# A change to a kernel

A Trainium2 kernel in Tile. Each change is traced through the code before it is run; then its result is given, and at the end why.

## The kernel

This version passes the check below. Parts that the changes do not touch are left out, as marked.

~~~python
from contextlib import ExitStack
import numpy as np
import concourse.bass as bass
import concourse.tile as tile
from concourse import mybir
from concourse._compat import with_exitstack
from concourse.masks import make_identity
F32 = mybir.dt.float32
BF16 = mybir.dt.bfloat16
I32 = mybir.dt.int32
U32 = mybir.dt.uint32
AF = mybir.ActivationFunctionType
ALU = mybir.AluOpType
AX = mybir.AxisListType
PSUM = bass.MemoryType.PSUM
DRAM = bass.MemoryType.DRAM
SP = mybir.EngineType.SP
P = 128
D = 256
KC = D // P
SEG = 512
TT = SEG // P
E = 64
F = 64
TOPK = 4
EPS = 1e-5
H = 16
HD = D // H
HPB = P // HD
GR = 32
NG = P // GR
CH = 128
CAP = 40.0
QS = 256
def bc(ap, axis, n):
    a = ap.unsqueeze(axis)
    shape = list(a.shape)
    shape[axis] = n
    return a.to_broadcast(shape)
def track(steps, lo, hi):
    return [(lo + (hi - lo) * n / len(steps), step) for n, step in enumerate(steps)]
def merge(*tracks):
    for _, step in sorted((s for t in tracks for s in t), key=lambda s: s[0]):
        step()
@with_exitstack
def hybrid_kernel(ctx: ExitStack, tc: tile.TileContext, a: dict, out: bass.AP):
    nc = tc.nc
    B, T, _ = a["x"].shape
    N = B * T
    NSEG = N // SEG
    SPB = T // SEG
    NS = a["swd"].shape[0] // P
    NPAGE = (N * TOPK + E * (P - 1)) // P
    NPAIR = (NPAGE + 1) // 2
    USUAL = [(max(E + 2 + 10 * i, (i + 1) * SEG * TOPK // P + E // 2 + 6) + 1) // 2 for i in range(NSEG)]
    def seg_dram(t, i):
        b, s = divmod(i, SPB)
        return t[b, s * SEG : (s + 1) * SEG, :].rearrange("(t p) d -> p t d", p=P)
    const = ctx.enter_context(tc.tile_pool(name="const", bufs=1))
    dram = ctx.enter_context(tc.tile_pool(name="dram", bufs=1, space=DRAM))
    psum = ctx.enter_context(tc.tile_pool(name="psum", bufs=3, space=PSUM))
    def bank(tag, name, shape=None):
        return psum.tile(shape or [P, SEG], F32, tag=tag, bufs=dict(A=4, B=3, C=1)[tag], name=name)
    ident = const.tile([P, P], F32, name="ident")
    make_identity(nc, ident)
    eps_t = const.tile([P, 1], F32, name="eps_t")
    nc.vector.memset(eps_t, EPS)
    xs = [const.tile([P, TT, D], F32, name=f"x{i}") for i in range(NSEG)]
    nc.sync.dma_start(out=xs[0], in_=seg_dram(a["x"], 0))
    ones = const.tile([P, P], BF16, name="ones")
    nc.vector.memset(ones, 1.0)
    upper = const.tile([P, P], BF16, name="upper")
# ... lines 73 to 76 left out
    experts_i = const.tile([P, E], I32, name="experts_i")
    nc.gpsimd.iota(experts_i, pattern=[[1, E]], base=0, channel_multiplier=0)
    experts = const.tile([P, E], F32, name="experts")
    nc.vector.tensor_copy(out=experts, in_=experts_i)
    none = const.tile([P, E], F32, name="none")
    nc.vector.memset(none, 0.0)
    none_b = const.tile([P, E], BF16, name="none_b")
    nc.vector.memset(none_b, 0.0)
    first_row = const.tile([P, P], BF16, name="first_row")
    nc.gpsimd.memset(first_row, 0.0)
    nc.gpsimd.memset(first_row[0:1, :], 1.0)
    pages_i = const.tile([P, 2], I32, name="pages_i")
    nc.gpsimd.iota(pages_i, pattern=[[1, 2]], base=0, channel_multiplier=2)
    pages = const.tile([P, 2], F32, name="pages")
    nc.vector.tensor_copy(out=pages, in_=pages_i)
    usual = const.tile([P, NSEG], F32, name="usual")
    for i in range(NSEG):
        nc.gpsimd.memset(usual[:, i : i + 1], 2.0 * USUAL[i])
    wr_sb = const.tile([P, KC, E], F32, name="wr_sb")
    rbias = const.tile([P, E], F32, name="rbias")
    WD = KC * 2 * F
    wx = dram.tile([E, P, WD + P], F32, name="wx")
    sent = dram.tile([NPAIR * P, 2, D], F32, name="sent")
    made = dram.tile([NPAIR * P, 2, D], F32, name="made")
    rows_sent = sent.rearrange("r j d -> (r j) d")
    rows_made = made.rearrange("r j d -> (r j) d")
    def pairs_until(i):
        return min(NPAIR, (((i + 1) * SEG * TOPK + E * (P - 1)) // P + 1) // 2)
    PACE, LAG = 2, 7.0
    big = ctx.enter_context(tc.tile_pool(name="big", bufs=1))
    def wide(n, name):
        return big.tile([P, 4 * D], F32, tag=f"wide{n}", name=name)
    def load_router():
        nc.sync.dma_start(out=wr_sb, in_=a["router_w"].rearrange("(k p) f -> p k f", p=P))
        nc.sync.dma_start(out=rbias, in_=a["router_bias"].partition_broadcast(P))
    def load_shared(what, place=wide):
        got = []
        for n, w in enumerate(("swg", "swu", "swd")):
            t = place(n, f"{what}{w}").rearrange("p (k f) -> p k f", f=a[w].shape[1])
            nc.sync.dma_start(out=t, in_=a[w].rearrange("(k p) f -> p k f", p=P))
            got.append(t)
        return got
    def clear_pages(zeros, lo, hi):
        nc.sync.dma_start(
            out=sent[lo * P : hi * P].rearrange("(c p) j d -> p c (j d)", p=P),
            in_=bc(zeros, 1, hi - lo),
        )
# ... lines 124 to 136 left out
    W, Z = 2 * CH, CH - 1
    tab = dram.tile([P, H, W], F32, name="tab")
    def layernorm(pool, tiles, i, rows=None):
        n = len(tiles)
        mv = pool.tile([P, n, 2], F32, tag="ln_mv", name=f"mv_{i}")
        for t, xt in enumerate(tiles):
            st = pool.tile([P, 6], F32, tag="ln_st", name=f"st_{i}_{t}")
            nc.vector.bn_stats(out=st, in_=xt)
            nc.vector.bn_aggr(out=mv[:, t, :], in_=st)
        rstd = pool.tile([P, n], F32, tag="ln_rstd", name=f"rstd_{i}")
        nc.scalar.activation(out=rstd, in_=mv[:, :, 1], func=AF.Sqrt, bias=eps_t)
        nc.vector.reciprocal(out=rstd, in_=rstd)
        off = pool.tile([P, n], F32, tag="ln_off", name=f"off_{i}")
        nc.vector.scalar_tensor_tensor(
            out=off, in0=mv[:, :, 0], scalar=-1.0, in1=rstd, op0=ALU.mult, op1=ALU.mult
        )
        where, bufs = rows or (pool, 2)
        xn = where.tile([P, n, D], F32, tag="ln_xn", bufs=bufs, name=f"xn_{i}")
        for t, xt in enumerate(tiles):
            nc.scalar.activation(
                out=xn[:, t, :], in_=xt, func=AF.Identity, scale=rstd[:, t : t + 1],
                bias=off[:, t : t + 1],
            )
        return xn
    def transposed(xn, n, xnT, i):
        for k in range(KC):
            tp = bank("B", f"tp_{i}_{k}", [P, n * P])
            for t in range(n):
                nc.tensor.transpose(
                    tp[:, t * P : (t + 1) * P], xn[:, t, k * P : (k + 1) * P], ident
                )
            nc.any.tensor_copy(out=xnT[:, k, :], in_=tp)
    class Ffn:
        def __init__(self, name, pool, keep, deep):
            self.name, self.pool, self.keep = name, pool, keep
            self.deep = deep
            self.xnT, self.pick, self.turned, self.weights = {}, {}, None, None
            self.rows = (pool, 2)
            self.end, self.room = none, None
            self.upto = self.keep.tile([P, NSEG, E], F32, tag="upto", bufs=1, name=f"upto_{name}")
        def route(self, i):
            pool, nm = self.pool, f"{self.name}{i}"
            st = {}
            def norm():
                st["xn"] = layernorm(pool, [xs[i][:, t, :] for t in range(TT)], nm, self.rows)
                self.xnT[i] = self.turned(i)
                transposed(st["xn"], TT, self.xnT[i], nm)
            def logits():
                xnT = self.xnT[i]
                lp = bank("B", f"lp_{nm}", [P, TT, E])
                for t in range(TT):
                    for k in range(KC):
                        nc.tensor.matmul(
                            lp[:, t, :], lhsT=xnT[:, k, t * P : (t + 1) * P], rhs=wr_sb[:, k, :],
                            start=(k == 0), stop=(k == KC - 1),
                        )
                lg = pool.tile([P, TT, E], F32, tag="lg", name=f"lg_{nm}")
                nc.scalar.copy(out=lg, in_=lp)
                st["lg"] = lg
            def pick():
                lg = st["lg"]
                sel = pool.tile([P, TT, E], F32, tag="sel", bufs=1, name=f"sel_{nm}")
                nc.vector.tensor_add(out=sel, in0=lg, in1=bc(rbias, 1, TT))
                m8 = pool.tile([P, TT, 8], F32, tag="m8", name=f"m8_{nm}")
                ix = pool.tile([P, TT, 8], U32, tag="ix", name=f"ix_{nm}")
# ... lines 202 to 204 left out
                ixf = pool.tile([P, TT, TOPK], F32, tag="ixf", name=f"ixf_{nm}")
                nc.vector.tensor_copy(out=ixf, in_=ix[:, :, :TOPK])
                oh = pool.tile([P, TT, TOPK, E], BF16, tag="oh", bufs=1, name=f"oh_{nm}")
# ... lines 208 to 212 left out
            def rank():
                rk = bank("B", f"rk_{nm}", [P, TT + 1, E])
                sums = pool.tile([P, TT, TOPK - 1, E], BF16, tag="tmp", bufs=1, name=f"sums_{nm}")
# ... lines 216 to 223 left out
                for t in range(TT):
                    terms.append((rk[:, t + 1 :, :], ones, bc(picked[:, t, :], 1, TT - t)))
                room = bc(self.room if i else none_b, 1, TT + 1)
                nc.tensor.matmul(rk, lhsT=first_row, rhs=room, start=True, stop=False)
                for n, (o, l, r) in enumerate(terms):
                    nc.tensor.matmul(o, lhsT=l, rhs=r, start=False, stop=n + 1 == len(terms))
                st["rk"] = rk
            def place():
                rk, end = st["rk"], self.end
                total = rk[:, TT, :]
                def small(n, dt=F32):
                    return pool.tile([P, E], dt, tag=f"bk_{n}", bufs=1, name=f"{n}_{nm}")
                count = small("count", I32)
                nc.vector.tensor_scalar_add(out=count, in0=total, scalar1=float(P - 1))
                nc.vector.tensor_scalar(
                    out=count, in0=count, scalar1=P.bit_length() - 1, scalar2=None,
                    op0=ALU.logical_shift_right,
                )
# ... lines 242 to 244 left out
                nc.vector.tensor_tensor_scan(
                    out=upto, data0=none, data1=new,
                    initial=self.upto[:, i - 1, E - 1 : E] if i else 0.0, op0=ALU.add, op1=ALU.add,
                )
                nc.vector.tensor_sub(out=jump, in0=upto, in1=new)
# ... lines 250 to 252 left out
                pos, far = (
                    pool.tile([P, TT, E], F32, tag=n, bufs=b, name=f"{n}_{nm}")
# ... lines 255 to 262 left out
                if i + 1 < NSEG:
# ... lines 264 to 269 left out
                    self.end = pool.tile([P, E], F32, tag="bk_end", name=f"end_{nm}")
                    nc.vector.tensor_add(out=self.end, in0=end, in1=more)
                    self.room = pool.tile([P, E], BF16, tag="bk_room", name=f"room_{nm}")
# ... lines 273 to 278 left out
            def of_picked(oh, v, what):
                tmp = pool.tile([P, TT, TOPK, E], F32, tag="tmp", bufs=1, name=f"{what}t_{nm}")
                nc.vector.tensor_mul(out=tmp, in0=oh, in1=bc(v, 2, TOPK))
                got = self.keep.tile([P, TT * TOPK], F32, tag=what, name=f"{what}_{nm}")
                nc.vector.tensor_reduce(
                    out=got, in_=tmp.rearrange("p t k e -> p (t k) e"), axis=AX.X, op=ALU.add
                )
                return got
            def weigh():
                row = of_picked(st["oh"], st["pos"], "row")
                to, sl, pg = (
                    self.keep.tile([P, TT * TOPK], U32, tag=n, bufs=b, name=f"{n}_{nm}")
                    for n, b in (("to", None), ("to_sl", 2), ("to_pg", 2))
                )
                nc.vector.tensor_copy(out=to, in_=row)
# ... lines 294 to 304 left out
                )
                nc.vector.tensor_tensor(out=to, in0=to, in1=sl, op=ALU.bitwise_or)
                nc.vector.tensor_tensor(out=to, in0=to, in1=pg, op=ALU.bitwise_or)
                st["to"] = to
                w = of_picked(st["oh"], st["lg"], "w")
                wv = w.rearrange("p (t k) -> p t k", k=TOPK)
                mx = pool.tile([P, TT], F32, tag="mx", name=f"mx_{nm}")
                nc.vector.tensor_reduce(out=mx, in_=wv, axis=AX.X, op=ALU.max)
                nc.vector.tensor_sub(out=wv, in0=wv, in1=bc(mx, 2, TOPK))
                nc.scalar.activation(out=w, in_=w, func=AF.Exp)
                sm = pool.tile([P, TT], F32, tag="sm", name=f"sm_{nm}")
                nc.vector.tensor_reduce(out=sm, in_=wv, axis=AX.X, op=ALU.add)
                nc.vector.reciprocal(out=sm, in_=sm)
                nc.vector.tensor_mul(out=wv, in0=wv, in1=bc(sm, 2, TOPK))
                self.pick[i] = dict(to=to, w=w)
            def send(t):
                for k in range(TOPK):
                    c = t * TOPK + k
                    ins = nc.gpsimd.indirect_dma_start(
                        out=rows_sent[: pairs_until(i) * 2 * P, :],
                        out_offset=bass.IndirectOffsetOnAxis(ap=st["to"][:, c : c + 1], axis=0),
                        in_=st["xn"][:, t, :], in_offset=None,
                    )
                    group = f"sends_{self.name}"
                    tc.declare_no_dep(
                        ins.ins, group=group, reason="each token has a row of its own"
                    )
                    tc.add_to_no_dep_group(group, ins.ins)
            return [norm, logits, pick, rank, place, weigh], [lambda t=t: send(t) for t in range(TT)]
        def shared(self, i):
            nm = f"{self.name}{i}"
            st = {}
            def up(c):
                if c == 0:
                    st["h"] = self.pool.tile([P, NS, SEG], F32, tag="sh", bufs=1, name=f"sh_{nm}")
                s = slice(c * P, (c + 1) * P)
                g, u = bank("A", f"g_{nm}_{c}"), bank("A", f"u_{nm}_{c}")
                for ps, w in ((g, self.weights[0]), (u, self.weights[1])):
                    for k in range(KC):
                        nc.tensor.matmul(
                            ps, lhsT=w[:, k, s], rhs=self.xnT[i][:, k, :],
                            start=(k == 0), stop=(k == KC - 1),
                        )
                h = st["h"][:, c, :]
                nc.scalar.activation(out=h, in_=g, func=AF.Silu)
                nc.vector.tensor_mul(out=h, in0=u, in1=h)
            def down(q):
                o = bank("C", f"o_{nm}_{q}", [P, 2, D])
                for t in range(2):
                    s = slice((2 * q + t) * P, (2 * q + t + 1) * P)
                    for c in range(NS):
                        nc.tensor.matmul(
                            o[:, t, :], lhsT=st["h"][:, c, s], rhs=self.weights[2][:, c, :],
                            start=(c == 0), stop=(c == NS - 1),
                        )
                xt = xs[i][:, 2 * q : 2 * q + 2, :]
                nc.vector.tensor_add(out=xt, in0=o, in1=xt)
            return [lambda c=c: up(c) for c in range(NS)] + [
                lambda q=q: down(q) for q in range(TT // 2)
            ]
        def plan(self):
            before = self.pool.tile([P, 2, NSEG * E], F32, tag="tmp", bufs=1, name=f"before_{self.name}")
            nc.vector.tensor_tensor(
                out=before, in0=bc(self.upto.rearrange("p s e -> p (s e)"), 1, 2),
                in1=bc(pages, 2, NSEG * E), op=ALU.is_le,
            )
            taking = self.pool.tile([P, 2], F32, tag="taking", bufs=1, name=f"taking_{self.name}")
            nc.vector.tensor_reduce(out=taking, in_=before, axis=AX.X, op=ALU.add)
            over = self.pool.tile([P, NSEG], F32, tag="over", bufs=1, name=f"over_{self.name}")
            nc.vector.tensor_tensor(out=over, in0=self.upto[:, :, E - 1], in1=usual, op=ALU.is_gt)
            some = self.pool.tile([P, 1], F32, tag="some", bufs=1, name=f"some_{self.name}")
            nc.vector.tensor_reduce(out=some, in_=over, axis=AX.X, op=ALU.add)
            self.over = self.pool.tile([P, 1], I32, tag="n_over", bufs=1, name=f"n_over_{self.name}")
            nc.vector.tensor_copy(out=self.over, in_=some)
            self.owner = self.pool.tile([P, 2], I32, tag="plan", bufs=1, name=f"owner_{self.name}")
            nc.vector.tensor_copy(out=self.owner, in_=taking)
            nc.vector.tensor_scalar(
                out=self.owner, in0=self.owner, scalar1=E - 1, scalar2=None, op0=ALU.bitwise_and
            )
        def in_order(self, arm, until=None):
            if until:
                return arm(until)
            n = nc.values_load(
                self.over[0:1, 0:1], min_val=0, max_val=NSEG,
                skip_runtime_bounds_check_because="plan() counts segments",
            )
            with tc.If(n < 1) as as_usual:
                arm(lambda i: USUAL[i])
            with as_usual.Else():
                arm(pairs_until)
        def routed(self, pool, until):
            st, first, last = {}, until(0), until(NSEG - 1)
            def load(p):
                nm = f"{self.name}{p}"
                _, got = nc.values_load_multi_w_load_instructions(
                    self.owner[p : p + 1, :], engines=[SP], min_val=0, max_val=E - 1,
                    skip_runtime_bounds_check_because="place() counts at most E - 1 experts",
                )
                x = pool.tile([P, 2, D], F32, tag="rx", bufs=self.deep[0], name=f"rx_{nm}")
                w = pool.tile([P, 2, WD + P], F32, tag="rw", bufs=self.deep[0], name=f"rw_{nm}")
                nc.sync.dma_start(out=x, in_=sent[p * P : (p + 1) * P])
                for j, e in enumerate(got):
                    nc.sync.dma_start(
                        out=w[:, j], in_=wx[bass.ds(e, 1)].rearrange("e p c -> p (e c)")
                    )
                st[p] = dict(x=x, w=w)
            def up(p):
                nm, s = f"{self.name}{p}", st[p]
                tp = bank("B", f"rt_{nm}", [P, KC, 2, P])
                for j in range(2):
                    for k in range(KC):
                        nc.tensor.transpose(
                            tp[:, k, j, :], s["x"][:, j, k * P : (k + 1) * P], ident
                        )
                xT = pool.tile([P, KC, 2, P], F32, tag="rxT", bufs=2, name=f"rxT_{nm}")
                nc.vector.tensor_copy(out=xT, in_=tp)
                s["xT"] = xT
            def mid(p):
                nm, s = f"{self.name}{p}", st[p]
                gu = bank("A", f"rg_{nm}", [P, 2, P])
                for j in range(2):
                    for k in range(KC):
                        nc.tensor.matmul(
                            gu[:, j, :], lhsT=s["w"][:, j, k * 2 * F : (k + 1) * 2 * F],
                            rhs=s["xT"][:, k, j, :], start=(k == 0), stop=(k == KC - 1),
                        )
                act = pool.tile([P, 2, P], F32, tag="rs", bufs=2, name=f"rs_{nm}")
                nc.scalar.activation(out=act[F:], in_=gu[:F], func=AF.Silu)
                h = pool.tile([P, 2, P], F32, tag="rh", bufs=2, name=f"rh_{nm}")
                nc.vector.tensor_mul(out=h[:F], in0=gu[F:], in1=act[F:])
                nc.scalar.copy(out=h[F:], in_=h[:F])
                s["h"] = h
            def down(p):
                nm, s = f"{self.name}{p}", st.pop(p)
                y = pool.tile([P, 2, D], F32, tag="ry", bufs=self.deep[1], name=f"ry_{nm}")
                for c in range(2):
                    r = slice(c * F, (c + 1) * F)
                    yp = bank("B", f"rp_{nm}_{c}", [P, 2, P])
                    for j in range(2):
                        nc.tensor.matmul(
                            yp[:, j, :], lhsT=s["h"][r, j, :], rhs=s["w"][r, j, WD:],
                            start=True, stop=True,
                        )
                    copy = nc.vector.tensor_copy if c and p < first else nc.scalar.copy
                    copy(out=y[:, :, c * P : (c + 1) * P], in_=yp)
                nc.scalar.dma_start(out=made[p * P : (p + 1) * P], in_=y)
            def step(p):
                if p < last:
                    load(p)
                for d, f in ((2, up), (3, mid), (4, down)):
                    if 0 <= p - d < last:
                        f(p - d)
            return track([lambda p=p: step(p) for p in range(last + 4)], 0, last + 4)
        def gather(self, i, pool, until):
            nm, s = f"{self.name}{i}", self.pick[i]
            ready = [min(until(NSEG - 1), until(i) + PACE * t) for t in range(TT)]
            got = {}
            def fetch(t):
                y = pool.tile([P, TOPK, D], F32, tag="gy", bufs=self.deep[2], name=f"gy_{nm}_{t}")
                for k in range(TOPK):
                    c = t * TOPK + k
                    nc.gpsimd.indirect_dma_start(
                        out=y[:, k, :], out_offset=None,
                        in_=rows_made[: ready[t] * 2 * P, :],
                        in_offset=bass.IndirectOffsetOnAxis(ap=s["to"][:, c : c + 1], axis=0),
                    )
                got[t] = y
            def add(t):
                for k in range(TOPK):
                    c = t * TOPK + k
                    tc.keep_in_program_order(nc.vector.scalar_tensor_tensor(
                        out=xs[i][:, t, :], in0=got[t][:, k, :], scalar=s["w"][:, c : c + 1],
                        in1=xs[i][:, t, :], op0=ALU.mult, op1=ALU.add,
                    ))
            return [lambda t=t: fetch(t) for t in range(TT)], [lambda t=t: add(t) for t in range(TT)]
        def gathers(self, pool, until):
            out = []
            for i in range(NSEG):
                at = until(i) + 3.5
                fetch, add = self.gather(i, pool, until)
                out += [track(fetch, at, at + PACE * TT), track(add, at + LAG, at + LAG + PACE * TT)]
            return out
    def stage_1(ctx: ExitStack, ffn, pf):
        pa = ctx.enter_context(tc.tile_pool(name="pa", bufs=1))
        rvk = pa.tile([P, KC, 3 * D], F32, name="rvk")
        wout = pa.tile([P, KC, D], F32, name="wout")
        w_t = pa.tile([P, KC], F32, name="w_t")
        u_t = pa.tile([P, KC], F32, name="u_t")
        nc.sync.dma_start(out=rvk, in_=a["W_rvk"].rearrange("(k p) d -> p k d", p=P))
        nc.sync.dma_start(out=w_t, in_=a["time_decay"])
        nc.sync.dma_start(out=u_t, in_=a["time_first"])
        nc.sync.dma_start(out=wout, in_=a["W_out"].rearrange("(k p) d -> p k d", p=P))
        for i in range(1, NSEG):
            nc.sync.dma_start(out=xs[i], in_=seg_dram(a["x"], i))
        load_router()
        ffn.weights = load_shared("f1_")
        zeros = pa.tile([P, 2 * D], F32, name="zeros")
        nc.vector.memset(zeros, 0.0)
        done = 0
        for i in range(NSEG):
            clear_pages(zeros, done, pairs_until(i))
            done = pairs_until(i)
        w_neg = pa.tile([P, KC], F32, name="w_neg")
        nc.scalar.activation(out=w_neg, in_=w_t, func=AF.Exp)
        nc.vector.tensor_scalar_mul(out=w_t, in0=w_neg, scalar1=-1.0)
        u_cap, cap = pa.tile([P, KC], F32, name="u_cap"), pa.tile([P, 1], F32, name="cap")
        nc.vector.tensor_scalar(
            out=u_cap, in0=u_t, scalar1=-1.0, scalar2=CAP, op0=ALU.mult, op1=ALU.add
        )
        nc.vector.memset(cap, CAP)
        carry = {}
        def wkv(i):
            st = {}
            def norm():
                xn = layernorm(pf, [xs[i][:, t, :] for t in range(TT)], f"a{i}")
                st["xnT"] = pa.tile([P, KC, SEG], F32, tag="xnTa", bufs=2, name=f"xnT_a{i}")
                transposed(xn, TT, st["xnT"], f"a{i}")
            def project(hf, what):
                ps = bank("A", f"rvk_{i}_{hf}_{what}")
                lo = what * D + hf * P
                for k in range(KC):
                    nc.tensor.matmul(
                        ps, lhsT=rvk[:, k, lo : lo + P], rhs=st["xnT"][:, k, :],
                        start=(k == 0), stop=(k == KC - 1),
                    )
                return ps
            def work(tag, hf, width=SEG, bufs=2):
                return pa.tile([P, width], F32, tag=tag, bufs=bufs, name=f"{tag}_{i}_{hf}")
            def inputs(hf):
                r, v, k = work("r", hf, bufs=3), work("v", hf, bufs=3), work("k", hf)
                nc.scalar.copy(out=k, in_=project(hf, 2))
                nc.scalar.copy(out=v, in_=project(hf, 1))
                nc.scalar.activation(out=r, in_=project(hf, 0), func=AF.Tanh, scale=0.5)
                st[hf] = dict(r=r, v=v, k=k)
            def start(t, hf, n, first):
                if i % SPB == 0:
                    nc.vector.memset(t[:, 0:1], first)
                else:
                    nc.vector.tensor_copy(out=t[:, 0:1], in_=carry[hf][n][:, SEG:])
                carry.setdefault(hf, {})[n] = t
            def weights(hf):
                s = st[hf]
                k = s["k"]
                o = work("o", hf, SEG + 1, bufs=3)
                start(o, hf, "o", -1e38)
                nc.vector.tensor_tensor_scan(
                    out=o[:, 1:], data0=w_t[:, hf : hf + 1].to_broadcast([P, SEG]), data1=k,
                    initial=o[:, 0:1], op0=ALU.add, op1=ALU.max,
                )
                nc.vector.tensor_sub(out=k, in0=k, in1=o[:, :SEG])
                a2, b2, c = (work(n, hf) for n in ("a2", "b2", "c"))
                nc.scalar.activation(out=a2, in_=k, func=AF.Relu, bias=w_neg[:, hf : hf + 1])
                nc.scalar.activation(
                    out=b2, in_=k, func=AF.Relu, scale=-1.0, bias=w_t[:, hf : hf + 1]
                )
                nc.scalar.activation(
                    out=c, in_=k, func=AF.Relu, scale=-1.0, bias=u_cap[:, hf : hf + 1]
                )
                nc.scalar.activation(out=a2, in_=a2, func=AF.Exp, scale=-1.0)
                nc.scalar.activation(out=b2, in_=b2, func=AF.Exp, scale=-1.0)
                nc.scalar.activation(out=c, in_=c, func=AF.Exp, scale=-1.0, bias=cap)
                s.update(a2=a2, b2=b2, c=c)
            def sums(hf):
                s = st[hf]
                v, a2, b2, c = (s[n] for n in ("v", "a2", "b2", "c"))
                p, q = (work(n, hf, SEG + 1, bufs=3) for n in "pq")
                start(q, hf, "q", 0.0)
                start(p, hf, "p", 0.0)
                nc.vector.tensor_tensor_scan(
                    out=q[:, 1:], data0=a2, data1=b2, initial=q[:, 0:1], op0=ALU.mult, op1=ALU.add
                )
                den, inv = work("den", hf), work("inv", hf)
                nc.vector.tensor_add(out=den, in0=c, in1=q[:, :SEG])
                nc.scalar.activation(out=inv, in_=den, func=AF.Ln)
                nc.scalar.activation(out=inv, in_=inv, func=AF.Exp, scale=-1.0)
                nc.vector.tensor_mul(out=b2, in0=b2, in1=v)
                nc.vector.tensor_tensor_scan(
                    out=p[:, 1:], data0=a2, data1=b2, initial=p[:, 0:1], op0=ALU.mult, op1=ALU.add
                )
                y = pa.tile([P, SEG], F32, tag=f"y{hf}", bufs=2, name=f"y_{i}_{hf}")
                num = a2
                nc.vector.tensor_mul(out=num, in0=c, in1=v)
                nc.vector.tensor_add(out=num, in0=num, in1=p[:, :SEG])
                nc.vector.scalar_tensor_tensor(
                    out=num, in0=s["r"], scalar=1.0, in1=num, op0=ALU.add, op1=ALU.mult
                )
                nc.vector.tensor_mul(out=den, in0=den, in1=inv)
                nc.vector.scalar_tensor_tensor(
                    out=inv, in0=den, scalar=2.0, in1=inv, op0=ALU.subtract, op1=ALU.mult
# ... lines 594 to 598 left out
            def output(h):
                op = bank("B", f"op_{i}_{h}", [P, 2, D])
                for t in range(2):
                    c0 = (2 * h + t) * P
                    for hf in range(KC):
                        nc.tensor.matmul(
                            op[:, t, :], lhsT=st[f"y{hf}"][:, c0 : c0 + P], rhs=wout[:, hf, :],
                            start=(hf == 0), stop=(hf == KC - 1),
                        )
                xt = xs[i][:, 2 * h : 2 * h + 2, :]
                nc.vector.tensor_add(out=xt, in0=op, in1=xt)
            return norm, inputs, weights, sums, output
        g16 = const.tile([H, 1], F32, name="g16")
        nc.sync.dma_start(out=g16, in_=a["gamma"])
        pw16 = pf.tile([H, W], F32, tag="lg", name="pw16")
# ... lines 614 to 625 left out
        tracks = []
        for i in range(NSEG):
            norm, inputs, weights, sums, output = wkv(i)
            at = 2 * i
            tracks.append([(at - 2.9, norm)])
            for hf in range(KC):
                tracks.append([
                    (at + hf - 2 + 0.1 * n, lambda f=f, hf=hf: f(hf))
                    for n, f in ((0, inputs), (10, weights), (20, sums))
                ])
            tracks.append(track([lambda f=output, h=h: f(h) for h in range(TT // 2)], at + 1.6, at + 1.7))
            choose, send = ffn.route(i)
            tracks.append(track(choose, at + 1.8, at + 3.3))
            tracks.append(track(send, at + 3.3, at + 3.4))
            behind = max(0, i - NSEG + 4)
            tracks.append(track(ffn.shared(i), at + 2.2 + 2 * behind, at + 4.2 + 2 * behind))
        merge(*tracks)
        ffn.plan()
    def stage_2(ctx: ExitStack):
        pb = ctx.enter_context(tc.tile_pool(name="pb", bufs=1))
        pw = ctx.enter_context(tc.tile_pool(name="pw", bufs=2))
        NQ = T // QS
        CPQ = QS // CH
# ... lines 649 to 652 left out
        cols = {n: pb.tile([P, KC], F32, name=f"b_{n}") for n in ("bq", "bk", "bg", "gn_w", "gn_b")}
        for n, t in cols.items():
            nc.sync.dma_start(out=t, in_=a[n])
        bv_bc = pb.tile([P, D], F32, name="bv_bc")
        bo_3 = pb.tile([3, D], F32, name="bo_3")
        nc.sync.dma_start(out=bv_bc, in_=a["bv"].partition_broadcast(P))
        nc.sync.dma_start(out=bo_3, in_=a["bo"].partition_broadcast(3))
        bo_rows = pb.tile([3, D], BF16, name="bo_rows")
        part = pw.tile([3, D], BF16, tag="bo_part", bufs=1, name="bo_part")
        sums = pw.tile([3, D], F32, tag="bo_sums", bufs=1, name="bo_sums")
        nc.vector.memset(sums, 0.0)
        for n in range(3):
            with nc.allow_low_precision("the rest is in the next row"):
                nc.vector.tensor_copy(out=part, in_=bo_3)
            nc.vector.tensor_sub(out=bo_3, in0=bo_3, in1=part)
            nc.vector.scalar_tensor_tensor(
                out=sums, in0=part, scalar=ident[:3, n : n + 1], in1=sums, op0=ALU.mult, op1=ALU.add
            )
        with nc.allow_low_precision("each row is BF16"):
            nc.vector.tensor_copy(out=bo_rows, in_=sums)
        decay = pb.tile([P, H, CH], F32, name="decay")
# ... lines 674 to 677 left out
        qdec = pb.tile([P, KC, CH], F32, name="qdec")
# ... lines 679 to 686 left out
        hmask = pb.tile([P, HPB], F32, name="hmask")
# ... lines 688 to 696 left out
        odd = pb.tile([P, 2], F32, name="odd")
# ... lines 698 to 700 left out
        bq2 = pb.tile([P, KC, 2], F32, name="bq2")
        nc.vector.tensor_mul(out=bq2, in0=bc(cols["bq"], 2, 2), in1=bc(odd, 1, KC))
        stay = pb.tile([P, KC, P], F32, name="stay")
# ... lines 704 to 707 left out
        v_wide = [pb.tile([P, H // 2, 2, GR], F32, name=f"v_wide{n}") for n in range(2)]
        for t in v_wide:
            nc.gpsimd.memset(t, 0.0)
        def v_of(t):
            return bass.AP(
                tensor=t.tensor, offset=t.offset,
                ap=[list(t.ap[0]), [2 * GR, H // 2], [GR + HD, 2], [1, HD]],
            )
        hmean = pb.tile([P, HPB, HD], F32, name="hmean")
        nc.vector.tensor_scalar_mul(out=hmean, in0=bc(hmask, 2, HD), scalar1=1.0 / HD)
        def xtile(b, t):
            i, t = divmod(b * (T // P) + t, TT)
            return xs[i][:, t, :]
        def normed(b, s, what):
            xnT = pw.tile([P, KC, QS], F32, tag="xnTb", bufs=1, name=f"xnT_{what}{b}_{s}")
            tiles = [xtile(b, s * CPQ + t) for t in range(CPQ)]
            xn = layernorm(pw, tiles, f"{what}{b}_{s}")
            transposed(xn, CPQ, xnT, f"{what}{b}_{s}")
            return xnT
        def into(dst, func, bias):
            def take(m, ps):
                nc.scalar.activation(out=dst[:, m, :], in_=ps, func=func, bias=bias[:, m : m + 1])
            return take
        def project_T(take, w, xnT, name):
            for m in range(KC):
                ps = bank("B", f"{name}_{m}", [P, QS])
                for k in range(KC):
                    nc.tensor.matmul(
                        ps, lhsT=w[:, k, m * P : (m + 1) * P], rhs=xnT[:, k, :],
                        start=(k == 0), stop=(k == KC - 1),
                    )
                take(m, ps)
        def batch(b):
            retT = pb.tile([P, KC, T], F32, tag="retT", name=f"retT_{b}")
            gT = pb.tile([P, KC, T], F32, tag="gT", name=f"gT_{b}")
            seg, ch, S = {}, {}, {}
            def enter(j):
                s, jj = divmod(j, CPQ)
                nm = f"{b}_{j}"
                if jj == 0:
                    xnT = normed(b, s, "b")
                    kT = pw.tile([P, KC, QS], F32, tag="kT", bufs=1, name=f"kT_{nm}")
                    qx = pw.tile([P, KC, CPQ, 2, CH], F32, tag="qx", bufs=1, name=f"qx_{nm}")
                    qs = pw.tile([P, KC, CPQ, CH], F32, tag="qs", name=f"qs_{nm}")
                    def take_q(m, ps):
                        ps = ps.rearrange("p (c n) -> p c n", n=CH)
                        for b2 in range(2):
                            nc.scalar.activation(
                                out=qx[:, m, :, b2, :], in_=ps, func=AF.Identity,
                                scale=odd[:, b2 : b2 + 1], bias=bq2[:, m, b2 : b2 + 1],
                            )
                        nc.vector.scalar_tensor_tensor(
                            out=qs[:, m], in0=ps, scalar=cols["bq"][:, m : m + 1],
                            in1=bc(qdec[:, m, :], 1, CPQ), op0=ALU.add, op1=ALU.mult,
                        )
# ... lines 763 to 786 left out
                kd = pw.tile([P, H, HD], F32, tag="kd", name=f"kd_{nm}")
# ... lines 788 to 792 left out
                new = pw.tile([P, KC, P], F32, tag="S", name=f"S_{nm}")
# ... lines 794 to 810 left out
            def scores(j):
                sc = [bank("A", f"sc_{b}_{j}_{g}", [P, KC, 2, CH]) for g in range(NG)]
                for k in range(KC):
                    for g in range(NG):
                        r = slice(g * GR, (g + 1) * GR)
                        nc.tensor.matmul(
                            sc[g][:, k], lhsT=ch[j]["kT"][r, k, :], rhs=ch[j]["qx"][r, k],
                            start=True, stop=True,
                        )
                ch[j]["sc"] = sc
            def decayed(j, g):
                pm = pw.tile([P, KC, 2, CH], F32, tag="pm", bufs=5, name=f"pm_{b}_{j}_{g}")
                nc.vector.tensor_mul(
                    out=pm, in0=ch[j]["sc"][g],
                    in1=decay.rearrange("p (k g b) n -> p g k b n", k=KC, b=2)[:, g],
                )
                ch[j]["pm"][g] = pm
# ... lines 828 to 845 left out
            def part(j, g):
                if g == 0 and j < T // CH:
                    enter(j)
                    scores(j)
                if g == 1 and j > 0:
                    values(j - 1)
                if j < T // CH:
                    decayed(j, g)
            def stats():
                FM = 512
                mv = pw.tile([P, KC, 2], F32, tag="gmv", name=f"gmv_{b}")
                for k in range(KC):
                    st = pw.tile([P, T // FM, 6], F32, tag="gst", name=f"gst_{b}_{k}")
                    for f in range(T // FM):
                        nc.vector.bn_stats(out=st[:, f, :], in_=retT[:, k, f * FM : (f + 1) * FM])
                    nc.vector.bn_aggr(out=mv[:, k, :], in_=st)
                hm = hmean.rearrange("p h d -> p (h d)")
                mean = pw.tile([P, KC], F32, tag="gmean", name=f"gmean_{b}")
                dev = pw.tile([P, KC], F32, tag="gdev", name=f"gdev_{b}")
                scale = pw.tile([P, KC], F32, tag="gscale", name=f"gscale_{b}")
                mp = bank("B", f"mp_{b}", [P, KC])
                nc.tensor.matmul(mp, lhsT=hm, rhs=mv[:, :, 0], start=True, stop=True)
                nc.vector.tensor_copy(out=mean, in_=mp)
                nc.vector.tensor_sub(out=dev, in0=mv[:, :, 0], in1=mean)
                nc.vector.tensor_mul(out=dev, in0=dev, in1=dev)
                nc.vector.tensor_add(out=dev, in0=dev, in1=mv[:, :, 1])
                vp = bank("B", f"vp_{b}", [P, KC])
                nc.tensor.matmul(vp, lhsT=hm, rhs=dev, start=True, stop=True)
                nc.scalar.activation(out=scale, in_=vp, func=AF.Sqrt, bias=eps_t)
                nc.vector.reciprocal(out=scale, in_=scale)
                nc.vector.tensor_mul(out=scale, in0=scale, in1=cols["gn_w"])
                nc.vector.tensor_mul(out=mean, in0=mean, in1=scale)
                nc.vector.tensor_sub(out=mean, in0=cols["gn_b"], in1=mean)
                state.update(shift=mean, scale=scale)
            def output(s):
                shift, scale = state["shift"], state["scale"]
                c = slice(s * QS, (s + 1) * QS)
                for k in range(KC):
                    nc.scalar.activation(
                        out=retT[:, k, c], in_=retT[:, k, c], func=AF.Identity,
                        scale=scale[:, k : k + 1], bias=shift[:, k : k + 1],
                    )
                nc.vector.tensor_mul(out=gT[:, :, c], in0=retT[:, :, c], in1=gT[:, :, c])
                for t in range(s * CPQ, (s + 1) * CPQ):
                    op = bank("C", f"op_{b}_{t}", [P, D])
                    nc.tensor.matmul(op, lhsT=ones[:3, :], rhs=bo_rows, start=True, stop=False)
                    for k in range(KC):
                        nc.tensor.matmul(
                            op, lhsT=gT[:, k, t * P : (t + 1) * P], rhs=wo[:, k, :],
                            start=False, stop=(k == KC - 1),
                        )
                    xt = xtile(b, t)
                    nc.vector.tensor_add(out=xt, in0=op, in1=xt)
            return (
                [lambda j=j, g=g: part(j, g) for j in range(T // CH + 1) for g in range(NG)]
                + [stats]
                + [lambda s=s: output(s) for s in range(NQ)]
            )
        return batch
    keep = ctx.enter_context(tc.tile_pool(name="keep", bufs=NSEG))
    pf = ctx.enter_context(tc.tile_pool(name="pf", bufs=2))
    f1 = Ffn("f1_", pf, keep, (4, 2, 4))
    def right(name):
        return tc.tile_pool(name=name, bufs=2, side="right", reuse_waits="tile")
    BESIDE, FILL = 2, 3
    BATCH = 24
    EARLY = 3
    turned1 = ctx.enter_context(right("turned1"))
    def turned(pool, name, i, bufs):
        return pool.tile([P, KC, SEG], F32, tag="xnT", bufs=bufs, name=f"xnT_{name}_{i}")
    f1.turned = lambda i: turned(turned1, "f1", i, EARLY)
    with ExitStack() as own:
        stage_1(own, f1, pf)
    def first_layer(until):
        f2 = Ffn("f2_", pf, keep, (6, 4, 6))
        held = ExitStack()
        first = until(0) + 14
        cut = until(NSEG - 1) + 4 + LAG + PACE * TT
        with right("pr1") as pr, right("pg") as pg:
            batch = stage_2(held)
            batches = []
            for b in range(B):
                batches += track(batch(b), first + b * BATCH, first + (b + 1) * BATCH)
            merge(
                f1.routed(pr, until), *f1.gathers(pg, until), [s for s in batches if s[0] < cut]
            )
        with right("turned") as pt:
            f2.turned = lambda i: (
                turned(turned1, "f2", i, EARLY) if i < EARLY else turned(pt, "f2", i, NSEG - EARLY)
            )
            f2.rows = (pt, 3)
            f2.weights = load_shared(
                "f2_", lambda n, name: pt.tile([P, 4 * D], F32, tag=f"w{n}", bufs=1, name=name)
            )
            last = NSEG - SPB
            done = first + (B - 1) * BATCH
            lead = last - SPB
            at = [cut + (done - cut) * n / lead for n in range(lead)]
            at += [done + BATCH * n / SPB for n in range(SPB + 1)]
            beside = [[s for s in batches if s[0] >= cut]]
            for i in range(last):
                choose, send = f2.route(i)
                beside.append(track(choose + send, at[i], at[i + 1]))
                if i < BESIDE:
                    beside.append(track(f2.shared(i), at[i + 1], at[i + 3]))
            merge(*beside)
            held.close()
            ending = []
            for n, i in enumerate(range(last, NSEG)):
                choose, send = f2.route(i)
                ending += [
                    track(choose[:2], 0, 0.2), track(choose[2:], n + 0.2, n + 1),
                    track(send, SPB, SPB + 1),
                ]
            fill = []
            for i in range(BESIDE, BESIDE + FILL):
                fill += f2.shared(i)
            merge(*ending, track(fill, 1, SPB))
            f2.plan()
            with tc.tile_pool(name="pr2", bufs=2, reuse_waits="tile") as pr:
                f2.in_order(
                    lambda u: second_layer(f2, pr, u), pairs_until if until is pairs_until else None
                )
    def second_layer(f2, pr, until):
        side, stores = [], []
        for i in range(BESIDE + FILL, NSEG - 1):
            side += f2.shared(i)
        gathers = f2.gathers(pr, until)
        for i in range(NSEG):
            store = lambda i=i: nc.sync.dma_start(out=seg_dram(out, i), in_=xs[i])
            stores.append((gathers[2 * i + 1][-1][0] + 0.1, store))
        n = until(NSEG - 1)
        merge(
            f2.routed(pr, until), *gathers, stores, track(side, 0.5, n - 4),
            track(f2.shared(NSEG - 1), n - 3, n + 4 + LAG),
        )
    first_layer(pairs_until)
def _columns(v):
    return np.ascontiguousarray(v.reshape(-1, P).T)
def _layout(i):
    A, Bn, F = "L0_attn_a_", "L0_attn_b_", "L0_ffn_"
    def flat(w):
        return np.ascontiguousarray(w.transpose(1, 0, 2).reshape(w.shape[1], -1))
    return {
        "x": i[A + "x"],
        "W_rvk": np.ascontiguousarray(i[A + "W_rvk"].T),
        "W_out": np.ascontiguousarray(i[A + "W_out"].T),
        "time_decay": _columns(i[A + "time_decay"]),
        "time_first": _columns(i[A + "time_first"]),
        "wq": i[Bn + "wq"],
        "wk": i[Bn + "wk"],
        "wv": i[Bn + "wv"],
        "wg_b": i[Bn + "wg"],
        "wo": i[Bn + "wo"],
        "bq": _columns(i[Bn + "bq"]),
        "bk": _columns(i[Bn + "bk"]),
        "bg": _columns(i[Bn + "bg"]),
        "gn_w": _columns(i[Bn + "gn_w"]),
        "gn_b": _columns(i[Bn + "gn_b"]),
        "bv": i[Bn + "bv"],
        "bo": i[Bn + "bo"],
        "gamma": i[Bn + "gamma"].reshape(-1, 1),
        "router_w": i[F + "router_w"],
        "router_bias": i[F + "router_bias"],
        "wg": flat(i[F + "wg"]),
        "wu": flat(i[F + "wu"]),
        "wd": i[F + "wd"].reshape(-1, D),
        "swg": flat(i[F + "swg"]),
        "swu": flat(i[F + "swu"]),
        "swd": i[F + "swd"].reshape(-1, D),
    }
def kernel(**inputs):
    import concourse.bacc as bacc
    from concourse.bass_utils import run_bass_kernel_spmd
    nc = bacc.Bacc("TRN2", target_bir_lowering=False, num_devices=1)
    arrays, args = {}, {}
    for name, v in _layout({k: np.asarray(v) for k, v in inputs.items()}).items():
        v = np.ascontiguousarray(v)
        arrays[f"in_{name}_dram"] = v
        args[name] = nc.dram_tensor(
            f"in_{name}_dram", v.shape, mybir.dt.from_np(v.dtype), kind="ExternalInput"
        ).ap()
    shape = inputs["L0_attn_a_x"].shape
    out = nc.dram_tensor("out_0_dram", shape, F32, kind="ExternalOutput").ap()
    with tile.TileContext(nc) as tc:
        hybrid_kernel(tc, args, out)
    r = run_bass_kernel_spmd(nc, [arrays], core_ids=[0])
    return r.results[0]["out_0_dram"]
~~~

## The check

Each version is built for the chip and then run in the instruction-level simulator with its race detector on. The run must end, and the outputs must be finite and agree with the reference within bounds. A version can fail by a data race, a semaphore race, a deadlock, NaN or inf, wrong values, a read of memory that it has not written, or a refusal by the build. The simulator fills memory that was never written with NaN and refuses most reads of bytes that still belong to an earlier tile. Tile gives a tile its slot at its first write; tiles of one tag take their slots in the order in which the code first writes them, while other ready work may be reordered; a deadlock over slots is found when the kernel is built. The race detector takes semaphore waits and drains, with what follows from them, as order. Queue order serves between TensorE's matmuls and transposes, except in the row-tile case below; on another engine it does not order a compute instruction's write after an earlier compute instruction's read, whatever the distance. It also counts as data races, when nothing orders them, two engines on one PSUM bank and 32-partition quadrant, reads included; two matmuls from different row tiles of one tiling mode into one bank and quadrant; and two Pool instructions in which different Q7 cores both read or both write the same 16 partitions, the cores being counted from each operand's start partition. A wait on an engine's compute instruction covers its earlier compute instructions. Most reads of SBUF or PSUM bytes last written under another tensor's name are refused, padding included.

## Change 1, to the kernel above

~~~diff
--- before.py
+++ after.py
@@ -376,7 +376,7 @@
             nc.vector.tensor_reduce(out=some, in_=over, axis=AX.X, op=ALU.add)
             self.over = self.pool.tile([P, 1], I32, tag="n_over", bufs=1, name=f"n_over_{self.name}")
             nc.vector.tensor_copy(out=self.over, in_=some)
-            self.owner = self.pool.tile([P, 2], I32, tag="plan", bufs=1, name=f"owner_{self.name}")
+            self.owner = self.keep.tile([P, 2], I32, tag="plan", bufs=1, name=f"owner_{self.name}")
             nc.vector.tensor_copy(out=self.owner, in_=taking)
             nc.vector.tensor_scalar(
                 out=self.owner, in0=self.owner, scalar1=E - 1, scalar2=None, op0=ALU.bitwise_and
@@ -486,6 +486,7 @@
             return out
     def stage_1(ctx: ExitStack, ffn, pf):
         pa = ctx.enter_context(tc.tile_pool(name="pa", bufs=1))
+        rows = ffn.rows = (pa, 4)
         rvk = pa.tile([P, KC, 3 * D], F32, name="rvk")
         wout = pa.tile([P, KC, D], F32, name="wout")
         w_t = pa.tile([P, KC], F32, name="w_t")
@@ -516,7 +517,7 @@
         def wkv(i):
             st = {}
             def norm():
-                xn = layernorm(pf, [xs[i][:, t, :] for t in range(TT)], f"a{i}")
+                xn = layernorm(pf, [xs[i][:, t, :] for t in range(TT)], f"a{i}", rows)
                 st["xnT"] = pa.tile([P, KC, SEG], F32, tag="xnTa", bufs=2, name=f"xnT_a{i}")
                 transposed(xn, TT, st["xnT"], f"a{i}")
             def project(hf, what):
@@ -917,8 +918,8 @@
     with ExitStack() as own:
         stage_1(own, f1, pf)
     def first_layer(until):
-        f2 = Ffn("f2_", pf, keep, (6, 4, 6))
-        held = ExitStack()
+        arm, held = ExitStack(), ExitStack()
+        f2 = Ffn("f2_", pf, arm.enter_context(tc.tile_pool(name="keep2", bufs=NSEG)), (6, 4, 6))
         first = until(0) + 14
         cut = until(NSEG - 1) + 4 + LAG + PACE * TT
         with right("pr1") as pr, right("pg") as pg:
@@ -966,6 +967,7 @@
                 f2.in_order(
                     lambda u: second_layer(f2, pr, u), pairs_until if until is pairs_until else None
                 )
+        arm.close()
     def second_layer(f2, pr, until):
         side, stores = [], []
         for i in range(BESIDE + FILL, NSEG - 1):
@@ -979,7 +981,7 @@
             f2.routed(pr, until), *gathers, stores, track(side, 0.5, n - 4),
             track(f2.shared(NSEG - 1), n - 3, n + 4 + LAG),
         )
-    first_layer(pairs_until)
+    f1.in_order(first_layer)
 def _columns(v):
     return np.ascontiguousarray(v.reshape(-1, P).T)
 def _layout(i):
~~~

### Trace

1. The hunks, in order.
 - `self.owner` moves from `pf` (tag "plan", bufs=1) to `self.keep`, [P, 2] I32.
 - `rows = ffn.rows = (pa, 4)`: tag ln_xn in `pa`, four buffers of [P, 4, 256] F32, 4 KiB each.
 - wkv's `norm` passes `rows`.
 - `f2` keeps its tiles in a new pool "keep2", opened in `first_layer` on `arm`.
 - `arm.close()` ends `first_layer`.
 - `f1.in_order(first_layer)` replaces `first_layer(pairs_until)`.

2. Does `in_order` call both arms properly? With `until=None` it loads `self.over` and runs `arm(lambda i: USUAL[i])` under the If and `arm(pairs_until)` under the Else. In the first, `until is pairs_until` is false, so f2 nests a second If; in the other, f2 takes `return arm(until)`. `self.over` is written by `plan()` at the end of `stage_1`, before the load. Its writer is `tensor_copy`, under the same tile.

3. What of f1 is read in both arms, and could the first arm's trace take it away? `routed` reads `self.owner`; `gather` reads `to` and `w` from `pick`. The f1 tiles fill NSEG slots of tags "row", "to" and "w" in `keep`. f2 in `keep` would rotate onto them; with "keep2" it does not. `owner` at bufs=1 in `pf` would have been displaced by f2's; now f1's is in `keep` and f2's in `keep2`. That closes these tiles.

4. Are other tiles of f1 displaced in the first arm and read in the second? f2 reuses `pf` tags such as "n_over", "sh", "tmp", and `turned1`'s "xnT". f1's `over` is read only by the load ahead of the If; its `xnT` only in `stage_1`'s `shared`. `xs`, `wr_sb`, `rbias`, `sent`, `made` and `wx` are single long-lived tiles. Nothing printed is left exposed. `end` and `room` of f1 are also stage 1 only.

5. Pool nesting: keep2, then pb and pw by `held`; `held.close()`, then pr2 opens and closes, then `arm.close()`. The right-hand pools nest by `with`. Last in, first out holds in both arms.

6. ln_xn in `pa`: wkv norm of segment i is at 2i−2.9, route's norm starts at 2i+1.8, sends begin at 2i+3.3. Between route(0) at 1.8 and its sends at 3.3, only a(3) at 3.1 is first written. Four slots serve; a slot's next writer waits on earlier sends, which depend on nothing later. `pa` closes after `merge`, and Tile's releases carry the sends' reads.

7. Space in stage 1: `pa` grows 16 KiB and `pf` loses its two ln_xn buffers, 8 KiB, as f2 uses `(pt, 3)`. Net 8 KiB. Taking eight segments and NS = 4 (the shapes are not printed), a rough sum is const 36, big 12, keep 4, pf 23, turned1 12, pa about 96: near 183 KiB against about 208 in the Trainium skill's SBUF page. Left-out lines keep this from being exact. Later, keep2 adds about 4 KiB while pf gives 8 back.

8. Are USUAL bounds safe? `over` counts segments with `upto > usual`, usual = 2·USUAL[i] pages. In the If arm every row of segment i is below USUAL[i] pairs. USUAL[0] = (66+1)//2 = 33; USUAL[1] = 77//2 = 38, 76 pages; USUAL[7] = 167//2 = 83, below NPAIR 96. `gather` fetches from until(i)+3.5, and `down` of pair until(i)−1 runs in step until(i)+3, so `made` is written first.

9. Does the earlier schedule put a batch read before its adds? Taking B=4, T=1024: first = 47, 41 steps over 24, 0.585 each. Segment 0 adds at 43.5, 45.5, 47.5, 49.5; `enter(0)` at 47 reads tiles 0 and 1, already added; `enter(2)` at 51.7 reads tiles 2 and 3. Segment 1 ends at 54.5, `enter(4)` is at 56.4. Batch 1 starts at 71, segment 3 ends at 67.5. Batch 3 starts at 119, segment 7 ends at 99.5 and cut is 102. Order holds.

10. f2's routes: at[0] = 102 against batch 0's end at 71; at[4] = 119 against batch 2's end at 119, equal keys leaving the stable sort with the batch list first. No new engine operand appears; the new load is SBUF to register, as `routed` already does for owner.

11. Forecast: no fault is found. The riskiest access is f1's `to`, `w` and `owner` read in the Else arm after the If arm's trace, closed by `keep2` and the moved `owner`. Residual risk is the stage 1 space and nested conditionals. A pass is expected.

Verdict before the run: it passes the check (chance of passing: 77 in 100).

### Result

The version passed the check. It also gave the right result on a Trainium2 chip.

## Why change 1 passed

A near version deadlocked:

~~~text
DeadlockException: Deadlock detected!
Tile xn_f2_3_9521 (needed by I-9522, InstActivation from kernel.py::156) is waiting for a slot of tag 'ln_xn' of pool 'turned' (bufs=3); all of that tag's slots are held by xn_f2_0_8536, xn_f2_1_8879, xn_f2_2_9244.
Tile to_f2_0_8672 (needed by I-8675, InstTensorCopy from kernel.py::293) is waiting for a slot of tag 'to' of pool 'keep' (bufs=8); all of that tag's slots are held by to_f1_0_663, to_f1_1_1025, to_f1_2_1387, to_f1_3_1749, to_f1_4_2111, to_f1_5_2448, to_f1_6_2703, to_f1_7_2904.
[cut]
~~~

From that version to this one:

~~~diff
--- before.py
+++ after.py
@@ -377,5 +377,5 @@
             self.over = self.pool.tile([P, 1], I32, tag="n_over", bufs=1, name=f"n_over_{self.name}")
             nc.vector.tensor_copy(out=self.over, in_=some)
-            self.owner = self.pool.tile([P, 2], I32, tag="plan", bufs=1, name=f"owner_{self.name}")
+            self.owner = self.keep.tile([P, 2], I32, tag="plan", bufs=1, name=f"owner_{self.name}")
             nc.vector.tensor_copy(out=self.owner, in_=taking)
             nc.vector.tensor_scalar(
@@ -487,4 +487,5 @@
     def stage_1(ctx: ExitStack, ffn, pf):
         pa = ctx.enter_context(tc.tile_pool(name="pa", bufs=1))
+        rows = ffn.rows = (pa, 4)
         rvk = pa.tile([P, KC, 3 * D], F32, name="rvk")
         wout = pa.tile([P, KC, D], F32, name="wout")
@@ -517,5 +518,5 @@
             st = {}
             def norm():
-                xn = layernorm(pf, [xs[i][:, t, :] for t in range(TT)], f"a{i}")
+                xn = layernorm(pf, [xs[i][:, t, :] for t in range(TT)], f"a{i}", rows)
                 st["xnT"] = pa.tile([P, KC, SEG], F32, tag="xnTa", bufs=2, name=f"xnT_a{i}")
                 transposed(xn, TT, st["xnT"], f"a{i}")
@@ -918,6 +919,6 @@
         stage_1(own, f1, pf)
     def first_layer(until):
-        f2 = Ffn("f2_", pf, keep, (6, 4, 6))
-        held = ExitStack()
+        arm, held = ExitStack(), ExitStack()
+        f2 = Ffn("f2_", pf, arm.enter_context(tc.tile_pool(name="keep2", bufs=NSEG)), (6, 4, 6))
         first = until(0) + 14
         cut = until(NSEG - 1) + 4 + LAG + PACE * TT
@@ -965,6 +966,7 @@
             with tc.tile_pool(name="pr2", bufs=2, reuse_waits="tile") as pr:
                 f2.in_order(
-                    lambda u: second_layer(f2, pr, u), until
-                )
+                    lambda u: second_layer(f2, pr, u), pairs_until if until is pairs_until else None
+                )
+        arm.close()
     def second_layer(f2, pr, until):
         side, stores = [], []
~~~

The easiest place to break is the life of f1's tiles across the two arms. `f1.in_order(first_layer)` builds the whole rest of the kernel twice, and the Else arm's `gather` still reads `ap=s["to"][:, c : c + 1]` of f1 after the If arm has been written. So f1's `to` tiles stay held throughout the If arm.

The near version built f2 with `keep`. Its message shows the result: `to_f2_0` waits for tag 'to' of pool 'keep' (bufs=8), with all eight slots held by `to_f1_0` to `to_f1_7`. f2's sends need `st["to"]`, so `xn_f2_0` to `xn_f2_2` are likely stuck behind it and `xn_f2_3` finds no slot of 'ln_xn'.

Here `arm.enter_context(tc.tile_pool(name="keep2", bufs=NSEG))` gives each arm's f2 its own slots, and `arm.close()` ends them. Moving `self.owner` into `self.keep` does the same for tag "plan", which had one slot in `pf`; the cut message does not name it, and that move alone was not run.

The message shows the f1 tiles holding every slot of 'to'; the code shows their last reader, the Else arm's `gather`.

The trace in hindsight. The forecast was right. Step 3 decided it by separating f1's kept tiles from f2's.

Step 3, "would rotate onto them": f2's `to` would wait, all eight slots held, and the build would deadlock. Its "would have been displaced" for `owner` is the same slip: f2's `owner` would wait for the one slot of "plan" while f1's is still to be read in the Else arm.

Step 4, `xnT` "only in `stage_1`'s `shared`": `logits` reads `self.xnT[i]` too, also in stage 1, so its conclusion stands.

Step 10, "equal keys": batch 2's last step is at 119 − 24/41, about 118.4, strictly before 119.

Steps 7 to 10 assumed shapes; the message's bufs=8 supports eight segments, while NS = 4 and B = 4 stay unprinted. Step 7's total also leaned on left-out lines. The pass settles its space doubt and, for the arms that ran, the nested conditionals.

To carry over. When code is put into both arms of a Tile conditional, list each earlier tile that the second arm reads, and check that the first arm needs no more slots of that tile's tag in the same pool than the held tiles leave free.
